# A change to a kernel

A Trainium2 kernel in raw Bass for eight cores. Each change is traced through the code before it is run; then its result is given, and at the end why.

## The inputs

From the reference program:

~~~python
kernel_name = 'mk_prb_d1_jaxref_1024_6d8bc7'
~~~

The reference program's inputs, by name, type and shape, before any split over the cores:

~~~text
L0_attn_x: float32 [8, 4096, 1024]
L0_attn_Wq: float32 [1024, 1024]
L0_attn_Wk: float32 [1024, 1024]
L0_attn_Wv: float32 [1024, 1024]
L0_attn_Wf: float32 [1024, 256]
L0_attn_g_norm_w: float32 [256]
L0_attn_Wo: float32 [1024, 1024]
L0_ffn_W_r: float32 [1024, 1024]
L0_ffn_W_k: float32 [1024, 1024]
L0_ffn_W_v: float32 [1024, 1024]
L0_ffn_mu_r: float32 [1024]
L0_ffn_mu_k: float32 [1024]
~~~

## The kernel

This version passes the check below. Parts that the changes do not touch are left out, as marked.

~~~python
import contextlib
import numpy as np
import ml_dtypes
import concourse.bass as bass
import concourse.mybir as mybir
from concourse.bass_utils import run_bass_kernel_spmd
F32 = mybir.dt.float32
BF16 = mybir.dt.bfloat16
AF = mybir.ActivationFunctionType
ALU = mybir.AluOpType
AX = mybir.AxisListType.X
EPS = 1e-5
SCALE = 0.0625
SEMS = (
    "d_const", "d_x0", "d_x1", "d_F0", "d_F1", "d_out0", "d_out1",
    "d_row", "d_lbc", "d_letc", "d_kT", "d_xT0", "d_xT1", "d_oT0", "d_oT1",
    "d_wq", "d_wk", "d_wrt", "d_wf", "d_wv", "d_wkt", "d_wvt0", "d_wvt1", "d_wo",
    "v_seq",
    "v_init",
    "v_ln",
    "v_mixr", "v_mixk",
# ... lines 22 to 35 left out
    "v_max",
    "v_wvt",
    "v_vf",
    "v_wo",
    "s_seq", "s_rstd", "s_q", "s_k", "s_r", "s_v", "s_kf", "s_ocp", "s_ssq", "s_rms",
    "s_e", "s_l", "s_lam", "s_gate", "s_sme", "s_xT",
    "g_xn", "g_kact",
    "t_q", "t_k", "t_r", "t_v", "t_kf", "t_vf", "t_wo", "t_f", "t_d",
    "t_A", "t_ST", "t_lg", "t_hk", "t_hv", "t_PtT", "t_B", "t_o", "t_xT",
)
EVAC = {"q": "s_q", "k": "s_k", "r": "s_r", "v": "s_v", "kf": "s_kf", "vf": "v_vf", "wo": "v_wo"}
# ... lines 47 to 54 stand in the diff
        order += [("kf", 4 * s + 1)]
        order += [("wo", p + 2), ("wo", p + 3)] if s else []
        order += [("kf", 4 * s + 2), ("kf", 4 * s + 3), ("v", 4 * s + 3)]
        order += [("vf", 4 * s + g) for g in range(4)]
    return order + [("wo", 4 * (ns - 1) + g) for g in range(4)]
class Waits:
    def __init__(self, engine):
        self.engine, self.seen = engine, {}
    def wait_ge(self, sem, value):
        if value > self.seen.get(sem, 0):
            self.seen[sem] = value
            self.engine.wait_ge(sem, value)
def build_program(T=4096):
    nc = bass.Bass("TRN2", target_bir_lowering=False, dynamic_dma_scratch_size=4096)
    NCH = T // 128
    NS = T // 256
    x_d = nc.dram_tensor("x", [T, 1024], F32, kind="ExternalInput").ap()
    w_d = {nm: nc.dram_tensor(nm, [1024, 1024], F32, kind="ExternalInput").ap()
           for nm in ("wq", "wk", "wv", "wo", "wrt", "wkt", "wvt")}
    w_d["wf"] = nc.dram_tensor("wf", [1024, 256], F32, kind="ExternalInput").ap()
    mur_d = nc.dram_tensor("mur", [128, 8], F32, kind="ExternalInput").ap()
    muk_d = nc.dram_tensor("muk", [128, 8], F32, kind="ExternalInput").ap()
    gnw_d = nc.dram_tensor("gnw", [256], F32, kind="ExternalInput").ap()
    identb_d = nc.dram_tensor("identb", [128, 128], BF16, kind="ExternalInput").ap()
    mask4_d = nc.dram_tensor("mask4", [128, 512], BF16, kind="ExternalInput").ap()
    utri_d = nc.dram_tensor("utri", [128, 128], BF16, kind="ExternalInput").ap()
    out_d = nc.dram_tensor("out", [T, 1024], F32, kind="ExternalOutput").ap()
    row_d = nc.dram_tensor("lamrow", [2, 512], F32).ap()
    es = contextlib.ExitStack()
    with es:
        def sb(name, shape, dt):
            return es.enter_context(nc.sbuf_tensor(name, shape, dt))
        def ps(name, shape, dt=F32):
            return es.enter_context(nc.psum_tensor(name, shape, dt))
        w_sb = {nm: sb(nm + "_sb", [128, 8192], BF16)
                for nm in ("wq", "wk", "wv", "wo", "wrt", "wkt", "wvt")}
        w_sb["wf"] = sb("wf_sb", [128, 2048], BF16)
        identb = sb("identb_sb", [128, 128], BF16)
        mask4 = sb("mask4_sb", [128, 512], BF16)
        utri = sb("utri_sb", [128, 128], BF16)
        mur = sb("mur_sb", [128, 8], F32)
        muk = sb("muk_sb", [128, 8], F32)
        gn = sb("gn_sb", [128, 256], F32)
        c_eps = sb("c_eps", [128, 1], F32)
        c_one = sb("c_one", [128, 1], F32)
        xnT = [sb("xnT0", [128, 8 * 272], BF16), sb("xnT1", [128, 8 * 272], BF16)]
# ... lines 101 to 108 stand in the diff
        xb = [sb("xb0", [128, 1024], F32), sb("xb1", [128, 1024], F32)]
        F_sb = [sb("F0", [128, 1024], F32), sb("F1", [128, 1024], F32)]
        t_r = sb("t_r", [128, 2048], F32)
        krelu = [sb("krelu0", [128, 512], BF16), sb("krelu1", [128, 512], BF16)]
        t_e = sb("t_e", [128, 512], F32)
        t_l = sb("t_l", [128, 512], F32)
        l_hi = sb("l_hi", [128, 512], BF16)
        l_lo = sb("l_lo", [128, 512], BF16)
        lam = sb("lam", [128, 512], F32)
        linv = sb("linv", [128, 512], F32)
        lbc = sb("lbc", [128, 512], F32)
# ... lines 120 to 122 left out
        kT = sb("kT", [128, 2048], BF16)
# ... lines 124 to 133 left out
        o_bf = [sb("o_bf0", [128, 1024], BF16), sb("o_bf1", [128, 1024], BF16)]
# ... lines 135 to 142 left out
        v3 = sb("v3", [128, 8], F32)
        rstd = sb("rstd", [128, 8], F32)
        osc = sb("osc", [128, 8], F32)
        ssm = sb("ssm", [128, 8], F32)
        negmax = sb("negmax", [128, 2], F32)
        pD = [ps("pD0", [128, 512]), ps("pD1", [128, 512]), ps("pD2", [128, 512])]
        pA = ps("pA", [128, 512])
        pL = ps("pL", [128, 512])
        pO = [ps("pO0", [128, 512]), ps("pO1", [128, 512])]
        pT = ps("pT", [128, 1024], BF16)
        S = {n: es.enter_context(nc.semaphore(n)) for n in SEMS}
# ... lines 154 to 159 stand in the diff
        def _(e):
            w = Waits(e)
            def load_x(s):
                for j in (0, 1):
                    w.wait_ge(S["g_xn"], 2 * (s - 1) + j + 1)
                    c = 2 * s + j
                    e.dma_start(out=xb[j][:], in_=x_d[c * 128:(c + 1) * 128, :]).then_inc(S["d_x%d" % j], 16)
            def last_gates(s):
                w.wait_ge(S["s_lam"], s + 1)
                e.dma_start(out=row_d[s % 2:s % 2 + 1, :], in_=lam[127:128, :]).then_inc(S["d_row"], 16)
                w.wait_ge(S["d_row"], 16 * (s + 1))
# ... lines 171 to 174 left out
                e.dma_start(out=letc[:, (s % 2) * 4:(s % 2) * 4 + 4],
                            in_=row_d[s % 2, :].rearrange("(a p) -> p a", p=128),
                            allow_slow_non_contiguous=True).then_inc(S["d_letc"], 16)
# ... lines 178 to 181 left out
            def tokens_by_feature(c):
                s, j = c // 2, c % 2
                w.wait_ge(S["g_xn"], c + 1)
                w.wait_ge(S["t_v"], 4 * (s - 1))
                w.wait_ge(S["v_mixk"], 9 * (s - 1))
                e.dma_start_transpose(out=xnT3[s % 2][:, :, 16 + j * 128:144 + j * 128],
                                      in_=xn_bf[:, j * 1024:(j + 1) * 1024]).then_inc(S["d_xT%d" % j], 16)
            def out_by_feature(c):
                j = c % 2
                w.wait_ge(S["v_osc"], 4 * c + 4)
                w.wait_ge(S["t_wo"], 2 * (c - 1))
                e.dma_start_transpose(out=oT[j][:].rearrange("p (i t) -> p i t", i=8), in_=o_bf[j][:]
                                      ).then_inc(S["d_oT%d" % j], 16)
            load_x(0)
# ... lines 196 to 214 stand in the diff
                    load_x(s + 2)
                last_gates(s)
                if s > 0:
                    store(2 * s - 2)
                    store(2 * s - 1)
            out_by_feature(2 * NS - 2)
            out_by_feature(2 * NS - 1)
            store(2 * NS - 2)
            store(2 * NS - 1)
            w.wait_ge(S["d_out0"], 16 * NS)
            w.wait_ge(S["d_out1"], 16 * NS)
        @blk.gpsimd
        def _(e):
            w = Waits(e)
            def load_w(nm):
                e.dma_start(out=w_sb[nm][:].rearrange("p (i c) -> p i c", i=8),
                            in_=w_d[nm].rearrange("(i p) c -> p i c", p=128)).then_inc(S["d_" + nm], 16)
# ... lines 232 to 240 stand in the diff
                                    op0=ALU.add, op1=ALU.mult).then_inc(S["g_xn"], 1)
            def square(s, g):
                n = 4 * s + g
                w.wait_ge(S["s_kf"], n + 1)
                w.wait_ge(S["t_vf"], 4 * s)
                e.tensor_tensor(out=kact[:, g * 512:(g + 1) * 512], in0=krelu[n % 2][:],
                                in1=krelu[n % 2][:], op=ALU.mult).then_inc(S["g_kact"], 1)
            def add_x(c):
                j = c % 2
                w.wait_ge(S["v_vf"], 2 * c + 2)
                e.dma_start(out=F_sb[j][:], in_=x_d[c * 128:(c + 1) * 128, :], accum_op=ALU.add
# ... lines 252 to 258 stand in the diff
                e.dma_start(out=w_sb["wvt"][:].rearrange("p (i c) -> p i c", i=8)[:, :, half],
# ... lines 260 to 272 stand in the diff
        def _(e):
            w = Waits(e)
            def free_bank(kind, i):
                n = PLACE[kind, i]
                if n >= 3:
                    before, i3 = ORDER[n - 3]
                    w.wait_ge(S[EVAC[before]], i3 + 1)
            def by_feature(kind, s, g, wt, src):
                free_bank(kind, 4 * s + g)
                bank = bank_of(kind, 4 * s + g)
                for t2 in (0, 1):
# ... lines 284 to 287 left out
                m.then_inc(S["t_" + kind], 1)
            def by_token(kind, i, h2, wt, src, ready=None):
                free_bank(kind, i)
                bank = bank_of(kind, i)
                for d in range(8):
                    if ready is not None:
                        w.wait_ge(ready[0], ready[1] + d // 2 + 1)
                    m = e.matmul(out=bank[:], lhsT=src(d),
                                 rhs=wt[:, d * 1024 + h2 * 512:d * 1024 + h2 * 512 + 512],
                                 start=(d == 0), stop=(d == 7))
# ... lines 298 to 306 stand in the diff
                by_feature("k", s, g, w_sb["wk"], lambda d: xnT3[s % 2][:, d, 16:272])
            def r(s, g):
                w.wait_ge(S["d_wrt"], 16)
                w.wait_ge(S["v_mixr"], 8 * s + 8)
                j = g // 2
                by_token("r", 4 * s + g, g % 2, w_sb["wrt"],
                         lambda d: xr[:, d * 256 + j * 128:d * 256 + j * 128 + 128])
            def v(s, g):
                w.wait_ge(S["d_wv"], 16)
                j = g // 2
                by_token("v", 4 * s + g, g % 2, w_sb["wv"],
                         lambda d: xnT3[s % 2][:, d, 16 + j * 128:144 + j * 128])
            def kf(s, g):
                w.wait_ge(S["d_wkt"], 16)
                w.wait_ge(S["v_mixk"], 9 * s + 8)
                by_feature("kf", s, g, w_sb["wkt"], lambda d: xk[:, d * 256:(d + 1) * 256])
            def vf(s, g):
                w.wait_ge(S["v_wvt"], 2 * (g % 2) + 2)
                j = g // 2
                by_token("vf", 4 * s + g, g % 2, w_sb["wvt"],
                         lambda d: kact[:, d * 256 + j * 128:d * 256 + j * 128 + 128],
                         ready=(S["g_kact"], 4 * s))
            def wo(c, h2):
                w.wait_ge(S["d_wo"], 16)
                w.wait_ge(S["d_oT%d" % (c % 2)], 16 * (c // 2 + 1))
                by_token("wo", 2 * c + h2, h2, w_sb["wo"],
                         lambda d: oT[c % 2][:, d * 128:(d + 1) * 128])
            def gates(s):
                w.wait_ge(S["d_wf"], 16)
                w.wait_ge(S["v_lg"], 2 * s)
                for j in (0, 1):
                    for d in range(8):
                        m = e.matmul(out=pL[:, j * 256:(j + 1) * 256],
                                     lhsT=xnT3[s % 2][:, d, 16 + j * 128:144 + j * 128],
                                     rhs=w_sb["wf"][:, d * 256:(d + 1) * 256],
# ... lines 342 to 345 left out
                w.wait_ge(S["v_hilo"], s + 1)
                e.matmul(out=pL[:], lhsT=utri[:], rhs=l_hi[:], start=True, stop=False)
                e.matmul(out=pL[:], lhsT=utri[:], rhs=l_lo[:], start=False, stop=True).then_inc(S["t_d"], 1)
            def scores(c):
                s, j = c // 2, c % 2
                w.wait_ge(S["s_k"], 4 * s + 4)
                if j == 0:
                    w.wait_ge(S["v_bm"], c)
                else:
                    w.wait_ge(S["v_am"], c)
# ... lines 356 to 367 stand in the diff
                                    identity=identb[:])
                m.then_inc(S["t_ST"], 1)
            def logits(c):
                s, j = c // 2, c % 2
                w.wait_ge(S["v_am"], c + 1)
                w.wait_ge(S["v_Sp"], s + 1)
                w.wait_ge(S["v_Hbf"], c)
                if j == 0:
                    w.wait_ge(S["s_lam"], s + 1)
                else:
                    w.wait_ge(S["v_lg"], c)
                for h in range(4):
                    lg = pL[:, j * 256 + h * 64:j * 256 + h * 64 + 64]
                    e.matmul(out=lg, lhsT=Am[j][:, h * 128:(h + 1) * 128],
# ... lines 382 to 388 stand in the diff
            def updates(c):
                s, j = c // 2, c % 2
                w.wait_ge(S["d_kT"], 16 * (s + 1))
                w.wait_ge(S["v_Sp"], s + 1)
                w.wait_ge(S["s_v"], 4 * s + 2 * j + 2)
                w.wait_ge(S["s_ocp"], 2 * c)
                for h in range(4):
                    for ii in (0, 1):
                        m = e.matmul(out=pO[0][:, (ii * 4 + h) * 64:(ii * 4 + h) * 64 + 64],
                                     lhsT=kT[:, (4 * h + 2 * ii + j) * 128:(4 * h + 2 * ii + j) * 128 + 128],
# ... lines 399 to 408 left out
            def weights_by_slot(c):
# ... lines 410 to 413 left out
                for n in (0, 1):
                    m = e.transpose(out=pT[:, n * 128:(n + 1) * 128], in_=Pt[j][:, n * 128:(n + 1) * 128],
                                    identity=identb[:])
                m.then_inc(S["t_PtT"], 1)
            def token_weights(c):
                s, j = c // 2, c % 2
                w.wait_ge(S["v_PtT"], 2 * c + 2)
                w.wait_ge(S["v_ST"], s + 1)
                if j == 0:
                    w.wait_ge(S["v_am"], c + 2)
                else:
                    w.wait_ge(S["v_bm"], c)
                for n in (0, 1):
                    m = e.matmul(out=pA[:, n * 256:(n + 1) * 256],
                                 lhsT=ST[:, (2 * j + n) * 128:(2 * j + n) * 128 + 128],
                                 rhs=PtTz[j][:, n * 256:(n + 1) * 256], start=True, stop=True)
                m.then_inc(S["t_B"], 1)
            def read_out(c):
                s, j = c // 2, c % 2
                w.wait_ge(S["v_bm"], c + 1)
                w.wait_ge(S["v_Hv"], 2 * c)
                w.wait_ge(S["v_G"], c + 1)
                w.wait_ge(S["v_Gv"], 2 * c + 2)
                for h in range(4):
                    region = pO[h // 2][:, (h % 2) * 256:(h % 2) * 256 + 256]
                    e.matmul(out=region, lhsT=Bm[:, h * 128:(h + 1) * 128],
                             rhs=v_sb[:, j * 1024 + h * 256:j * 1024 + h * 256 + 256],
                             start=True, stop=False)
                    m = e.matmul(out=region, lhsT=PtTz[j][:, h * 128:(h + 1) * 128],
                                 rhs=Hv[:, (h // 2) * 256:(h // 2) * 256 + 256], start=False, stop=True)
                    if h % 2 == 1:
                        m.then_inc(S["t_o"], 1)
            def first_tokens(c):
                w.wait_ge(S["d_const"], 16 * 6)
                w.wait_ge(S["g_xn"], c + 1)
# ... lines 449 to 477 stand in the diff
                v(s, 1)
                v(s, 2)
                decays(s)
                scores(c1)
                kf(s, 0)
                if old:
                    wo(c0 - 2, 0)
                    wo(c0 - 2, 1)
                slots_by_slot(s)
                kf(s, 1)
                if old:
                    wo(c0 - 1, 0)
                    wo(c0 - 1, 1)
# ... lines 491 to 497 left out
                token_weights(c0)
                vf(s, 1)
                read_out(c0)
# ... lines 501 to 503 left out
            last = 2 * NS - 1
            updates(last)
            weights_by_slot(last)
            token_weights(last)
            read_out(last)
            for c in (last - 1, last):
                wo(c, 0)
                wo(c, 1)
        @blk.vector
        def _(e):
            w = Waits(e)
            step = [0]
            def seq(inst):
                step[0] += 1
                inst.then_inc(S["v_seq"], 1)
            def after():
                w.wait_ge(S["v_seq"], step[0])
            def norm_stats(s):
                w.wait_ge(S["g_xn"], 2 * s)
                w.wait_ge(S["s_rstd"], s)
                for j in (0, 1):
                    w.wait_ge(S["d_x%d" % j], 16 * (s + 1))
                    for b in (0, 1):
                        seq(e.bn_stats(out=bst[:, 12 * j + 6 * b:12 * j + 6 * b + 6],
                                       in_=xb[j][:, b * 512:(b + 1) * 512]))
                after()
                for j in (0, 1):
                    seq(e.bn_aggr(out=mv[:, 2 * j:2 * j + 2], in_=bst[:, 12 * j:12 * j + 12]))
                after()
                e.tensor_scalar_mul(out=negm[:], in0=mv[:].rearrange("p (j n) -> p j n", j=2)[:, :, 0],
                                    scalar1=-1.0).then_inc(S["v_ln"], 1)
            def weights(c):
# ... lines 536 to 538 left out
                e.tensor_tensor(out=Pt[j][:], in0=sm_e[j], in1=lam[:, j * 256:(j + 1) * 256],
                                op=ALU.mult).then_inc(S["v_pt"], 1)
            def weights_by_slot(c):
# ... lines 542 to 544 left out
                for p in (0, 1):
                    dst = PtTz[j][p * 64:p * 64 + 64, :].rearrange("q (n t) -> q n t", n=4)[:, p::2, :]
                    m = e.tensor_copy(out=dst, in_=pT[p * 64:p * 64 + 64, 0:256].rearrange(
                        "q (n t) -> q n t", n=2))
                    m.then_inc(S["v_PtT"], 1)
            def mask_b(c):
                w.wait_ge(S["t_B"], c + 1)
                w.wait_ge(S["t_o"], 2 * c)
                e.scalar_tensor_tensor(out=Bm[:], in0=pA[:], scalar=-1.0, in1=mask4[:],
                                       op0=ALU.mult, op1=ALU.mult).then_inc(S["v_bm"], 1)
            def mask_a(c):
                j = c % 2
                w.wait_ge(S["t_A"], c + 1)
                w.wait_ge(S["t_lg"], c - 1)
                e.scalar_tensor_tensor(out=Am[j][:], in0=pA[:], scalar=-SCALE, in1=mask4[:],
                                       op0=ALU.mult, op1=ALU.mult).then_inc(S["v_am"], 1)
            def key_state(c):
                w.wait_ge(S["t_hk"], c + 1)
                w.wait_ge(S["v_Hbf"], c)
                e.tensor_tensor(out=G[:], in0=pO[0][:], in1=G[:], op=ALU.add).then_inc(S["v_G"], 1)
            def key_decay(c):
# ... lines 566 to 568 left out
                g3 = G[:].rearrange("p (ii m) -> p ii m", ii=2)
                seq(e.tensor_tensor(out=g3, in0=g3, in1=lbc[:, j * 256:(j + 1) * 256].unsqueeze(1)
                                    .to_broadcast([128, 2, 256]), op=ALU.mult))
                after()
                w.wait_ge(S["t_lg"], c + 1)
# ... lines 574 to 577 left out
            def value_state(c):
# ... lines 579 to 581 left out
                w.wait_ge(S["d_letc"], 16 * ((c - 1) // 2 + 1))
                for n in (0, 1):
                    half = slice(n * 256, (n + 1) * 256)
                    m = e.scalar_tensor_tensor(out=Gv[:, half], in0=Gv[:, half], scalar=last_gate(c + 3, n),
                                               in1=pO[1][:, half], op0=ALU.mult, op1=ALU.add)
                    m.then_inc(S["v_Gv"], 1)
            def value_state_bf(c):
                s = c // 2
                w.wait_ge(S["t_o"], 2 * c + 2)
                w.wait_ge(S["d_letc"], 16 * (s + 1))
                w.wait_ge(S["v_Gv"], 2 * c + 2)
                for n in (0, 1):
                    half = slice(n * 256, (n + 1) * 256)
                    m = e.tensor_scalar(out=Hv[:, half], in0=Gv[:, half], scalar1=last_gate(c, n),
                                        scalar2=-1.0, op0=ALU.mult, op1=ALU.mult)
                    m.then_inc(S["v_Hv"], 1)
            def weight_sums(c):
                j = c % 2
                w.wait_ge(S["s_sme"], c + 1)
                seq(e.reduce_sum(out=ssm[:, 4 * j:4 * j + 4],
                                 in_=sm_e[j].rearrange("p (h m) -> p h m", h=4), axis=AX))
                after()
                seq(e.reciprocal(out=rs[:, 4 * j:4 * j + 4], in_=ssm[:, 4 * j:4 * j + 4]))
            def mean_squares(s):
                after()
                seq(e.tensor_tensor(out=v2[:], in0=rs[:], in1=rs[:], op=ALU.mult))
                after()
                w.wait_ge(S["s_ssq"], 8 * s + 8)
                w.wait_ge(S["s_rms"], s)
                e.tensor_tensor(out=v3[:], in0=ssq[:], in1=v2[:], op=ALU.mult).then_inc(S["v_v3"], 1)
            def out_scale(s):
                w.wait_ge(S["s_rms"], s + 1)
                w.wait_ge(S["v_osc"], 8 * s)
                seq(e.tensor_tensor(out=osc[:], in0=rstd[:], in1=rs[:], op=ALU.mult))
                after()
            def normalize_out(c):
                j = c % 2
                for h in range(4):
                    hs = slice(h * 256, (h + 1) * 256)
                    e.scalar_tensor_tensor(out=o_bf[j][:, hs], in0=o_bf[j][:, hs],
# ... lines 622 to 630 stand in the diff
                                    op=ALU.subtract))
                after()
            def mix_r(s, tiles):
                w.wait_ge(S["t_r"], 4 * s)
                for i in tiles:
                    b = i * 256
                    m = e.scalar_tensor_tensor(out=xr[:, b:b + 256], in0=xk[:, b:b + 256],
# ... lines 638 to 643 stand in the diff
                    b = i * 256
                    e.scalar_tensor_tensor(out=xk[:, b:b + 256], in0=xk[:, b:b + 256],
                                           scalar=muk[:, i:i + 1], in1=xnT3[s % 2][:, i, 15:271],
                                           op0=ALU.mult, op1=ALU.add).then_inc(S["v_mixk"], 1)
                w.wait_ge(S["v_mixk"], 9 * s + 8)
                e.tensor_copy(out=xnT3[1 - s % 2][:, :, 15], in_=xnT3[s % 2][:, :, 271]).then_inc(S["v_mixk"], 1)
            def split_log(s):
                w.wait_ge(S["s_l"], s + 1)
                w.wait_ge(S["t_d"], s)
                seq(e.tensor_copy(out=l_hi[:], in_=t_l[:]))
                after()
                e.tensor_tensor(out=l_lo[:], in0=t_l[:], in1=l_hi[:], op=ALU.subtract
                                ).then_inc(S["v_hilo"], 1)
            def slots(s):
# ... lines 658 to 660 left out
                e.scalar_tensor_tensor(out=Sp[:], in0=t_e[:], scalar=1.0, in1=linv[:],
                                       op0=ALU.subtract, op1=ALU.mult).then_inc(S["v_Sp"], 1)
            def slots_by_slot(s):
                w.wait_ge(S["t_ST"], s + 1)
                w.wait_ge(S["t_B"], 2 * s)
                e.tensor_copy(out=ST[:], in_=pT[:, 0:512]).then_inc(S["v_ST"], 1)
            def logits(c):
                s, j = c // 2, c % 2
                w.wait_ge(S["t_lg"], c + 1)
# ... lines 670 to 672 left out
                e.tensor_tensor(out=sm_lg, in0=pL[:, j * 256:(j + 1) * 256],
                                in1=lam[:, j * 256:(j + 1) * 256], op=ALU.mult).then_inc(S["v_lg"], 1)
# ... lines 675 to 677 left out
            def gated_ffn(s, g):
# ... lines 679 to 682 left out
                e.scalar_tensor_tensor(out=F_sb[g // 2][:, g % 2 * 512:g % 2 * 512 + 512], in0=t_r[:, g * 512:(g + 1) * 512], scalar=1.0,
                                       in1=bank_of("vf", n)[:], op0=ALU.add, op1=ALU.mult
                                       ).then_inc(S["v_vf"], 1)
            def add_attention(c, h2):
# ... lines 687 to 690 left out
                e.tensor_tensor(out=f, in0=bank_of("wo", 2 * c + h2)[:], in1=f, op=ALU.add
                                ).then_inc(S["v_wo"], 1)
            def halve_wvt():
                for h2 in (0, 1):
                    w.wait_ge(S["d_wvt%d" % h2], 16)
                    for n in (0, 1):
                        t = w_sb["wvt"][:].rearrange("p (i c) -> p i c", i=8)[
                            :, n * 4:n * 4 + 4, h2 * 512:(h2 + 1) * 512]
                        e.tensor_scalar_mul(out=t, in0=t, scalar1=0.5).then_inc(S["v_wvt"], 1)
            for t, val in ((c_eps, EPS), (c_one, 1.0), (letc, 0.0), (G, 0.0), (Gv, 0.0), (Hbf, 0.0),
                           (Hv, 0.0), (PtTz[0], 0.0), (PtTz[1], 0.0)):
                seq(e.memset(t[:], val))
            seq(e.memset(xnT3[0][:, :, 15], 0.0))
# ... lines 704 to 709 stand in the diff
                if old:
                    weights(c0 - 1)
                mix_difference(s)
                if old:
                    weights_by_slot(c0 - 1)
# ... lines 715 to 729 stand in the diff
                    out_scale(s - 1)
                    normalize_out(c0 - 2)
                split_log(s)
                mask_a(c0)
                if old:
# ... lines 735 to 740 stand in the diff
                slots_by_slot(s)
                if old:
                    add_attention(c0 - 1, 0)
                    add_attention(c0 - 1, 1)
                logits(c0)
                key_state(c0)
                weights(c0)
                value_state(c0)
                weights_by_slot(c0)
                if s == 0:
                    halve_wvt()
# ... lines 752 to 760 left out
            last = 2 * NS - 1
# ... lines 762 to 767 left out
            mean_squares(NS - 1)
            out_scale(NS - 1)
# ... lines 770 to 775 left out
        def _(e):
            w = Waits(e)
            step = [0]
            def seq(inst):
                step[0] += 1
                inst.then_inc(S["s_seq"], 1)
            def after():
                w.wait_ge(S["s_seq"], step[0])
            def norm_rstd(s):
                w.wait_ge(S["v_init"], 1)
                w.wait_ge(S["v_ln"], s + 1)
                w.wait_ge(S["g_xn"], 2 * s)
                seq(e.activation(out=lnr[:], in_=mv[:].rearrange("p (j n) -> p j n", j=2)[:, :, 1],
                                 func=AF.Ln, bias=c_eps[:, 0:1]))
                after()
# ... lines 791 to 804 stand in the diff
                w.wait_ge(S["v_vf"], 4 * s)
                e.activation(out=t_r[:, g * 512:(g + 1) * 512], in_=bank_of("r", 4 * s + g)[:],
                             func=AF.Tanh, scale=0.5).then_inc(S["s_r"], 1)
            def v(s, g):
                w.wait_ge(S["t_v"], 4 * s + g + 1)
                w.wait_ge(S["t_o"], 4 * s)
                e.copy(out=v_sb[:, g * 512:(g + 1) * 512], in_=bank_of("v", 4 * s + g)[:]
                       ).then_inc(S["s_v"], 1)
            def kf(s, g):
                n = 4 * s + g
                w.wait_ge(S["t_kf"], n + 1)
                w.wait_ge(S["g_kact"], n - 1)
                w.wait_ge(S["s_ssq"], 8 * s)
                e.activation(out=krelu[n % 2][:], in_=bank_of("kf", n)[:], func=AF.Relu
# ... lines 819 to 828 left out
            def decays(s):
                w.wait_ge(S["t_d"], s + 1)
                w.wait_ge(S["v_pt"], 2 * s)
                w.wait_ge(S["d_row"], 16 * s)
                seq(e.activation(out=lam[:], in_=pL[:], func=AF.Exp))
                e.activation(out=linv[:], in_=pL[:], func=AF.Exp, scale=-1.0).then_inc(S["s_lam"], 1)
            def softmax_exp(c):
                j = c % 2
                w.wait_ge(S["v_max"], c + 1)
                w.wait_ge(S["v_pt"], c - 1)
                e.activation(out=sm_e[j], in_=sm_lg, func=AF.Exp, bias=negmax[:, j:j + 1]
                             ).then_inc(S["s_sme"], 1)
# ... lines 841 to 846 stand in the diff
                           ).then_inc(S["s_ocp"], 1)
            def squares(c):
                s, j = c // 2, c % 2
                w.wait_ge(S["s_ocp"], 2 * c + 2)
                w.wait_ge(S["v_v3"], s)
                w.wait_ge(S["g_kact"], 4 * s + 4)
                w.wait_ge(S["s_ssq"], 4 * c)
                for h in range(4):
                    hs = slice(h * 256, (h + 1) * 256)
                    e.activation(out=krelu[h // 2][:, h % 2 * 256:h % 2 * 256 + 256], in_=o_bf[j][:, hs], func=AF.Square,
                                 accum_out=ssq[:, 4 * j + h:4 * j + h + 1]).then_inc(S["s_ssq"], 1)
            def out_rstd(s):
                w.wait_ge(S["v_v3"], s + 1)
                w.wait_ge(S["v_osc"], 8 * s)
# ... lines 861 to 890 stand in the diff
                v(s, 2)
                decays(s)
                kf(s, 0)
                kf(s, 1)
                softmax_exp(c0)
                kf(s, 2)
                kf(s, 3)
                v(s, 3)
                read_out(c0)
                softmax_exp(c1)
                squares(c0)
            last = 2 * NS - 1
            read_out(last)
            squares(last)
            out_rstd(NS - 1)
    return nc
def _prep_inputs(inputs):
    f32 = np.float32
    x = np.ascontiguousarray(np.asarray(inputs["L0_attn_x"], dtype=f32))
    com = {
        "wq": np.ascontiguousarray(np.asarray(inputs["L0_attn_Wq"], f32)),
        "wk": np.ascontiguousarray(np.asarray(inputs["L0_attn_Wk"], f32)),
        "wv": np.ascontiguousarray(np.asarray(inputs["L0_attn_Wv"], f32)),
        "wf": np.ascontiguousarray(np.asarray(inputs["L0_attn_Wf"], f32)),
        "wo": np.ascontiguousarray(np.asarray(inputs["L0_attn_Wo"], f32)),
        "wrt": np.ascontiguousarray(np.asarray(inputs["L0_ffn_W_r"], f32).T),
        "wkt": np.ascontiguousarray(np.asarray(inputs["L0_ffn_W_k"], f32).T),
        "wvt": np.ascontiguousarray(np.asarray(inputs["L0_ffn_W_v"], f32).T),
        "mur": np.ascontiguousarray(np.asarray(inputs["L0_ffn_mu_r"], f32).reshape(8, 128).T),
# ... lines 920 to 939 left out
~~~

## The check

Each version is built for the chip and then run in the instruction-level simulator with its race detector on. The run must end, and the outputs must be finite and agree with the reference within bounds. A version can fail by a data race, a semaphore race, a deadlock, NaN or inf, wrong values, a read of memory that it has not written, or a refusal by the build. The simulator fills memory that was never written with NaN and refuses most reads of bytes that still belong to an earlier tile.

## Change 1, to the kernel above

~~~diff
--- before.py
+++ after.py
@@ -47,8 +47,10 @@
 def dense_order(ns):
     order = []
     for s in range(ns):
-        for kind in ("q", "k", "r"):
-            order += [(kind, 4 * s + g) for g in range(4)]
+        for t in {0: (0, 1), 1: ()}.get(s, (s,)):
+            for kind in ("q", "k"):
+                order += [(kind, 4 * t + g) for g in range(4)]
+        order += [("r", 4 * s + g) for g in range(4)]
         p = 4 * (s - 1)
         order += [("v", 4 * s), ("v", 4 * s + 1), ("v", 4 * s + 2), ("kf", 4 * s)]
         order += [("wo", p), ("wo", p + 1)] if s else []
@@ -101,8 +103,8 @@
         xnT3 = [t[:].rearrange("p (i t) -> p i t", i=8) for t in xnT]
         xr = sb("xr", [128, 2048], BF16)
         xk = sb("xk", [128, 2048], BF16)
-        q_sb = sb("q_sb", [128, 2048], BF16)
-        k_sb = sb("k_sb", [128, 2048], BF16)
+        q_buf = sb("q_sb", [128, 2048], BF16)
+        k_buf = sb("k_sb", [128, 2048], BF16)
         v_sb = sb("v_sb", [128, 2048], BF16)
         kact = sb("kact", [128, 2048], BF16)
         xn_bf = sb("xn_bf", [128, 2048], BF16)
@@ -154,6 +156,10 @@
         blk = es.enter_context(nc.Block())
         ORDER = dense_order(NS)
         PLACE = {kg: n for n, kg in enumerate(ORDER)}
+        def q_of(s):
+            return q_buf if s else w_sb["wo"][:, 0:2048]
+        def k_of(s):
+            return k_buf if s else w_sb["wo"][:, 2048:4096]
         def bank_of(kind, i):
             return pD[PLACE[kind, i] % 3]
         @blk.sync
@@ -196,19 +202,18 @@
             for csrc, cdst in [(identb_d, identb), (mur_d, mur), (muk_d, muk), (mask4_d, mask4),
                                (utri_d, utri), (gnw_d.partition_broadcast(128), gn)]:
                 e.dma_start(out=cdst[:], in_=csrc).then_inc(S["d_const"], 16)
-            w.wait_ge(S["d_wq"], 16)
             load_x(1)
             def keys_by_token(s):
                 w.wait_ge(S["s_k"], 4 * s + 4)
                 w.wait_ge(S["t_hk"], 2 * s)
-                e.dma_start_transpose(out=kT[:].rearrange("p (n f) -> p n f", n=16), in_=k_sb[:]
+                e.dma_start_transpose(out=kT[:].rearrange("p (n f) -> p n f", n=16), in_=k_of(s)[:]
                                       ).then_inc(S["d_kT"], 16)
             for s in range(NS):
                 keys_by_token(s)
                 if s > 0:
                     out_by_feature(2 * s - 2)
                     out_by_feature(2 * s - 1)
-                if s + 1 < NS:
+                if 0 < s < NS - 1:
                     tokens_by_feature(2 * s + 2)
                     tokens_by_feature(2 * s + 3)
                 if s + 2 < NS:
@@ -232,9 +237,9 @@
             def normalize(s):
                 w.wait_ge(S["s_rstd"], s + 1)
                 for j in (0, 1):
-                    w.wait_ge(S["d_xT%d" % j], 16 * (s - 1))
-                    if s == 1:
-                        w.wait_ge(S["t_xT"], j + 1)
+                    w.wait_ge(S["d_xT%d" % j], 16 * (s - 2))
+                    if s in (1, 2):
+                        w.wait_ge(S["t_xT"], 2 * (s - 1) + j + 1)
                     w.wait_ge(S["d_x%d" % j], 16 * (s + 1))
                     e.tensor_scalar(out=xn_bf[:, j * 1024:(j + 1) * 1024], in0=xb[j][:],
                                     scalar1=negm[:, j:j + 1], scalar2=lnr[:, j:j + 1],
@@ -252,7 +257,10 @@
                             ).then_inc(S["d_F%d" % j], 16)
             load_w("wq")
             normalize(0)
-            for nm in ("wk", "wrt", "wf", "wv", "wkt"):
+            load_w("wk")
+            load_w("wrt")
+            normalize(1)
+            for nm in ("wf", "wv", "wkt"):
                 load_w(nm)
             for h2 in (0, 1):
                 half = slice(h2 * 512, (h2 + 1) * 512)
@@ -260,13 +268,14 @@
                             in_=w_d["wvt"].rearrange("(i p) c -> p i c", p=128)[:, :, half]
                             ).then_inc(S["d_wvt%d" % h2], 16)
             for s in range(NS):
-                if s + 1 < NS:
+                if 0 < s < NS - 1:
                     normalize(s + 1)
-                if s == 0:
-                    w.wait_ge(S["d_letc"], 16)
-                    load_w("wo")
                 for g in range(4):
                     square(s, g)
+                if s == 0:
+                    w.wait_ge(S["t_lg"], 2)
+                    w.wait_ge(S["d_kT"], 16)
+                    load_w("wo")
                 add_x(2 * s)
                 add_x(2 * s + 1)
         @blk.tensor
@@ -298,9 +307,9 @@
                 m.then_inc(S["t_" + kind], 1)
             def q(s, g):
                 w.wait_ge(S["d_wq"], 16)
-                w.wait_ge(S["s_xT"], 2)
-                w.wait_ge(S["d_xT0"], 16 * s)
-                w.wait_ge(S["d_xT1"], 16 * s)
+                w.wait_ge(S["s_xT"], min(2 * s + 2, 4))
+                w.wait_ge(S["d_xT0"], 16 * (s - 1))
+                w.wait_ge(S["d_xT1"], 16 * (s - 1))
                 by_feature("q", s, g, w_sb["wq"], lambda d: xnT3[s % 2][:, d, 16:272])
             def k(s, g):
                 w.wait_ge(S["d_wk"], 16)
@@ -356,12 +365,12 @@
                 for h in range(4):
                     for ii in (0, 1):
                         o = (2 * h + ii) * 256 + j * 128
-                        m = e.matmul(out=pA[:, h * 128:(h + 1) * 128], lhsT=k_sb[:, o:o + 128],
-                                     rhs=q_sb[:, o:o + 128], start=(ii == 0), stop=(ii == 1))
+                        m = e.matmul(out=pA[:, h * 128:(h + 1) * 128], lhsT=k_of(s)[:, o:o + 128],
+                                     rhs=q_of(s)[:, o:o + 128], start=(ii == 0), stop=(ii == 1))
                 m.then_inc(S["t_A"], 1)
             def slots_by_slot(s):
                 w.wait_ge(S["v_PtT"], 4 * s)
-                w.wait_ge(S["s_xT"], 2)
+                w.wait_ge(S["s_xT"], 4)
                 w.wait_ge(S["v_Sp"], s + 1)
                 for n in range(4):
                     m = e.transpose(out=pT[:, n * 128:(n + 1) * 128], in_=Sp[:, n * 128:(n + 1) * 128],
@@ -382,7 +391,7 @@
                              rhs=Sp[:, j * 256 + h * 64:j * 256 + h * 64 + 64], start=True, stop=False)
                     for ii in (0, 1):
                         o = (2 * h + ii) * 256 + j * 128
-                        m = e.matmul(out=lg, lhsT=q_sb[:, o:o + 128],
+                        m = e.matmul(out=lg, lhsT=q_of(s)[:, o:o + 128],
                                      rhs=Hbf[:, (ii * 4 + h) * 64:(ii * 4 + h) * 64 + 64],
                                      start=False, stop=(ii == 1))
                 m.then_inc(S["t_lg"], 1)
@@ -449,29 +458,45 @@
                 w.wait_ge(S["s_xT"], c)
                 for i in range(8):
                     m = e.transpose(out=pT[:, i * 128:(i + 1) * 128],
-                                    in_=xn_bf[:, c * 1024 + i * 128:c * 1024 + i * 128 + 128],
+                                    in_=xn_bf[:, c % 2 * 1024 + i * 128:c % 2 * 1024 + i * 128 + 128],
                                     identity=identb[:])
                 m.then_inc(S["t_xT"], 1)
             first_tokens(0)
             first_tokens(1)
+            for t in (0, 1):
+                for g in range(4):
+                    q(t, g)
+                for g in range(4):
+                    k(t, g)
+                if t == 0:
+                    first_tokens(2)
+                    first_tokens(3)
             for s in range(NS):
                 c0, c1, old = 2 * s, 2 * s + 1, s > 0
-                q(s, 0)
+                if s > 1:
+                    q(s, 0)
                 if old:
                     updates(c0 - 1)
                     weights_by_slot(c0 - 1)
-                q(s, 1)
-                q(s, 2)
-                if old:
+                if s == 1:
+                    r(s, 0)
+                    r(s, 1)
                     token_weights(c0 - 1)
-                q(s, 3)
-                k(s, 0)
-                if old:
+                    r(s, 2)
                     read_out(c0 - 1)
-                for g in (1, 2, 3):
-                    k(s, g)
-                for g in range(4):
-                    r(s, g)
+                    r(s, 3)
+                elif s > 1:
+                    q(s, 1)
+                    q(s, 2)
+                    token_weights(c0 - 1)
+                    q(s, 3)
+                    k(s, 0)
+                    read_out(c0 - 1)
+                    for g in (1, 2, 3):
+                        k(s, g)
+                if s != 1:
+                    for g in range(4):
+                        r(s, g)
                 gates(s)
                 scores(c0)
                 v(s, 0)
@@ -622,9 +647,9 @@
                                            scalar=osc[:, 4 * j + h:4 * j + h + 1], in1=gn[:],
                                            op0=ALU.mult, op1=ALU.mult).then_inc(S["v_osc"], 1)
             def mix_difference(s):
-                w.wait_ge(S["s_xT"], 2)
-                w.wait_ge(S["d_xT0"], 16 * s)
-                w.wait_ge(S["d_xT1"], 16 * s)
+                w.wait_ge(S["s_xT"], min(2 * s + 2, 4))
+                w.wait_ge(S["d_xT0"], 16 * (s - 1))
+                w.wait_ge(S["d_xT1"], 16 * (s - 1))
                 w.wait_ge(S["t_kf"], 4 * s)
                 seq(e.tensor_tensor(out=xk[:].rearrange("p (i t) -> p i t", i=8),
                                     in0=xnT3[s % 2][:, :, 16:272], in1=xnT3[s % 2][:, :, 15:271],
@@ -638,6 +663,21 @@
                                                scalar=mur[:, i:i + 1], in1=xnT3[s % 2][:, i, 15:271],
                                                op0=ALU.mult, op1=ALU.add)
                     m.then_inc(S["v_mixr"], 1)
+            def mix_r_early(s):
+                w.wait_ge(S["s_xT"], 4)
+                w.wait_ge(S["t_r"], 4 * s)
+                w.wait_ge(S["v_mixk"], 9 * s)
+                for n in (0, 1):
+                    t = slice(4 * n, 4 * n + 4)
+                    seq(e.tensor_tensor(out=o_bf[n][:].rearrange("p (i t) -> p i t", i=4),
+                                        in0=xnT3[s % 2][:, t, 16:272], in1=xnT3[s % 2][:, t, 15:271],
+                                        op=ALU.subtract))
+                after()
+                for i in range(8):
+                    b = i % 4 * 256
+                    e.scalar_tensor_tensor(out=xr[:, i * 256:i * 256 + 256], in0=o_bf[i // 4][:, b:b + 256],
+                                           scalar=mur[:, i:i + 1], in1=xnT3[s % 2][:, i, 15:271],
+                                           op0=ALU.mult, op1=ALU.add).then_inc(S["v_mixr"], 1)
             def mix_k(s):
                 w.wait_ge(S["v_mixr"], 8 * s + 8)
                 for i in range(8):
@@ -704,6 +744,7 @@
             after()
             e.memset(krelu[0][:], 0.0).then_inc(S["v_init"], 1)
             norm_stats(0)
+            norm_stats(1)
             w.wait_ge(S["d_const"], 16 * 6)
             for s in range(NS):
                 c0, c1, old = 2 * s, 2 * s + 1, s > 0
@@ -715,15 +756,17 @@
                     key_state(c0 - 1)
                     value_state(c0 - 1)
                     key_decay(c0 - 1)
-                mix_r(s, range(0, 4))
+                if s != 1:
+                    mix_r(s, range(0, 4))
                 if old:
                     mask_b(c0 - 1)
-                mix_r(s, range(4, 8))
+                if s != 1:
+                    mix_r(s, range(4, 8))
                 if old:
                     value_state_bf(c0 - 1)
                     weight_sums(c0 - 1)
                 mix_k(s)
-                if s + 1 < NS:
+                if 0 < s < NS - 1:
                     norm_stats(s + 1)
                 if old:
                     mean_squares(s - 1)
@@ -735,6 +778,8 @@
                     normalize_out(c0 - 1)
                 mask_a(c1)
                 slots(s)
+                if s == 0:
+                    mix_r_early(1)
                 if old:
                     add_attention(c0 - 2, 0)
                     add_attention(c0 - 2, 1)
@@ -791,14 +836,16 @@
                 e.activation(out=lnr[:], in_=lnr[:], func=AF.Exp, scale=-0.5).then_inc(S["s_rstd"], 1)
             def q(s, g):
                 w.wait_ge(S["t_q"], 4 * s + g + 1)
-                w.wait_ge(S["t_lg"], 2 * s)
-                e.activation(out=q_sb[:, g * 512:(g + 1) * 512], in_=bank_of("q", 4 * s + g)[:],
+                if s > 1:
+                    w.wait_ge(S["t_lg"], 2 * s)
+                e.activation(out=q_of(s)[:, g * 512:(g + 1) * 512], in_=bank_of("q", 4 * s + g)[:],
                              func=AF.Silu).then_inc(S["s_q"], 1)
             def k(s, g):
                 w.wait_ge(S["t_k"], 4 * s + g + 1)
-                w.wait_ge(S["t_A"], 2 * s)
-                w.wait_ge(S["d_kT"], 16 * s)
-                e.activation(out=k_sb[:, g * 512:(g + 1) * 512], in_=bank_of("k", 4 * s + g)[:],
+                if s > 1:
+                    w.wait_ge(S["t_A"], 2 * s)
+                    w.wait_ge(S["d_kT"], 16 * s)
+                e.activation(out=k_of(s)[:, g * 512:(g + 1) * 512], in_=bank_of("k", 4 * s + g)[:],
                              func=AF.Silu).then_inc(S["s_k"], 1)
             def r(s, g):
                 w.wait_ge(S["t_r"], 4 * s + g + 1)
@@ -841,6 +888,7 @@
             def read_out(c):
                 j = c % 2
                 w.wait_ge(S["d_oT%d" % j], 16 * (c // 2))
+                w.wait_ge(S["v_mixr"], 16)
                 for half in (0, 1):
                     w.wait_ge(S["t_o"], 2 * c + half + 1)
                     e.copy(out=o_bf[j][:, half * 512:(half + 1) * 512], in_=pO[half][:]
@@ -861,30 +909,47 @@
                 seq(e.activation(out=rstd[:], in_=v3[:], func=AF.Ln, scale=1.0 / 256.0, bias=c_eps[:, 0:1]))
                 after()
                 e.activation(out=rstd[:], in_=rstd[:], func=AF.Exp, scale=-0.5).then_inc(S["s_rms"], 1)
+            def first_tokens(s):
+                for c in (2 * s, 2 * s + 1):
+                    w.wait_ge(S["t_xT"], c + 1)
+                    w.wait_ge(S["v_init"], 1)
+                    e.copy(out=xnT3[s][:, :, 16 + c % 2 * 128:144 + c % 2 * 128],
+                           in_=pT[:].rearrange("p (i t) -> p i t", i=8)).then_inc(S["s_xT"], 1)
             norm_rstd(0)
-            for c in (0, 1):
-                w.wait_ge(S["t_xT"], c + 1)
-                w.wait_ge(S["v_init"], 1)
-                e.copy(out=xnT3[0][:, :, 16 + c * 128:144 + c * 128],
-                       in_=pT[:].rearrange("p (i t) -> p i t", i=8)).then_inc(S["s_xT"], 1)
+            first_tokens(0)
+            for t in (0, 1):
+                for g in range(4):
+                    q(t, g)
+                if t == 0:
+                    norm_rstd(1)
+                for g in range(4):
+                    k(t, g)
+                if t == 0:
+                    first_tokens(1)
             for s in range(NS):
                 c0, c1, old = 2 * s, 2 * s + 1, s > 0
-                for g in range(4):
-                    q(s, g)
-                k(s, 0)
+                if s > 1:
+                    for g in range(4):
+                        q(s, g)
+                    k(s, 0)
+                if s == 1:
+                    r(s, 0)
+                    r(s, 1)
                 if old:
                     read_out(c0 - 1)
-                k(s, 1)
-                k(s, 2)
+                if s > 1:
+                    k(s, 1)
+                    k(s, 2)
                 if old:
                     squares(c0 - 1)
-                k(s, 3)
-                for g in range(4):
+                if s > 1:
+                    k(s, 3)
+                for g in range(2 if s == 1 else 0, 4):
                     r(s, g)
                 if old:
                     out_rstd(s - 1)
                 gate_log(s)
-                if s + 1 < NS:
+                if 0 < s < NS - 1:
                     norm_rstd(s + 1)
                 v(s, 0)
                 v(s, 1)
~~~

### Trace

1. Hunks in order.
 - `dense_order`: steps 0 and 1 put both q/k sets first; this drives `PLACE` and the banks `pD[n % 3]`.
 - `q_sb`/`k_sb` become `q_buf`/`k_buf`, same size. `q_of(0)`/`k_of(0)` are columns 0:2048 and 2048:4096 of `w_sb["wo"]`.
 - Sync: a `d_wq` wait goes, `keys_by_token` reads `k_of(s)`, and `tokens_by_feature` starts at chunk 4.
 - GpSimd: waits on `d_xT*` and `t_xT` shift, `normalize(1)` moves early, `load_w("wo")` moves behind the squares with waits on `t_lg` and `d_kT`.
 - Tensor: `s_xT`/`d_xT` counts, `xn_bf` index `c % 2`, a prologue for steps 0 and 1, a new step 1.
 - Vector: `mix_difference` counts, new `mix_r_early` using `o_bf`, `norm_stats(1)` early.
 - Scalar: conditional waits in q and k, `v_mixr` in `read_out`, a prologue, reordered step 1.

2. Bank order. ORDER begins q0-3, k0-3, q4-7, k4-7, r0-3, v0. Step 1 adds r4-7, v4, and so on; step 2 adds q8-11, k8-11, r8-11. Tensor issues q(0), k(0), q(1), k(1), then r(0,g); at step 1 it issues only r, and from step 2 it has the old form. Scalar evacuates in that order. For r0, `n - 3` is k5, so the wait is `s_k` ≥ 6. For r4, r5, r6 the predecessors are vf1, vf2, vf3; r7 follows r4 (`s_r` ≥ 5); v4 follows r5. The table and the issue agree.

3. Start-up. Does any queue wait in a circle? Vector runs `norm_stats(0)`, then `norm_stats(1)` needing `g_xn` ≥ 2, `s_rstd` ≥ 1 and `d_x` ≥ 32. `load_x(1)` needs `g_xn` ≥ 1 and 2, given by `normalize(0)`, which needs `norm_rstd(0)`. Constants are issued before `load_x(1)`, so the later `d_const` wait is met. Scalar's `norm_rstd(1)` stands between q(0) and k(0) and needs only `v_ln` ≥ 2 and `g_xn` ≥ 2. `normalize(1)` needs `s_rstd` ≥ 2 and `t_xT` ≥ 1, 2. Tensor's `first_tokens(2)` needs `g_xn` ≥ 3 and `s_xT` ≥ 2; `first_tokens(3)` needs `s_xT` ≥ 3, which scalar gives after k(0). The chain only runs forward.

4. `xn_bf`, `negm`, `lnr`, `pT`. `normalize(1)` overwrites `xn_bf` half j after `t_xT` ≥ j+1; `normalize(2)` after `t_xT` ≥ 3 and 4; `normalize(3)` after `d_xT` ≥ 16, and the first transposing DMA is now chunk 4 or 5, so 16 means step 2 has been read. `norm_rstd(1)` rewrites `lnr` after `g_xn` ≥ 2. Each `first_tokens(c)` transpose into `pT` waits `s_xT` ≥ c, and `slots_by_slot` waits for 4. Covered.

5. `xnT3[1]` for step 1. Scalar's `first_tokens(1)` writes columns 16 to 271 and raises `s_xT` to 4; q(1) and `mix_difference(1)` wait `min(4, 4)` = 4. Column 15 comes from the last copy of `mix_k(0)`, a disjoint write. `mix_r_early(1)` reads 15:271 after `v_mixk` ≥ 9, which counts that copy. At step 2 q waits `d_xT` ≥ 16, the first DMA on each semaphore. That DMA overwrites `xnT3[0]` after `t_v` ≥ 4 and `v_mixk` ≥ 9; gates(0) and the q/k reads precede the last v(0) on tensor. At step 3 the counts are 8 and 18; `mix_k(1)` follows `mix_r_early`. Closed.

6. The borrowed `wo` columns. Can `load_w("wo")` overwrite live data? q_of(0) is read by scores and logits of chunks 0 and 1; k_of(0) by scores and the kT DMA. `w.wait_ge(S["t_lg"], 2)` means logits(1) completed; it waited `v_am` ≥ 2, which waited `t_A` ≥ 2, so scores are finished. `w.wait_ge(S["d_kT"], 16)` ends the DMA read, 16 being the full count, as the Trainium skill's DMA page requires. First writes by scalar precede reads through `s_k` ≥ 4. `wo(0, …)` reads weights after `d_wo` ≥ 16. Closed.

7. Does that load deadlock? It follows `square(0,0..3)`, so vf(0,·) gets `g_kact` beforehand. logits(1) needs vector and scalar work of step 0, none of which needs `wo` or `add_x(0)` in the printed lines. The place of logits(1) in tensor's queue is left out, yet nothing printed there waits on the new load. The dropped `d_letc` wait guarded no byte of `wo`.

8. Unconditional q and k at step 1: `q_buf` and `k_buf` have no earlier user. At step 2 q waits `t_lg` ≥ 4 and k waits `t_A` ≥ 4 and `d_kT` ≥ 32, which cover step 1's readers. `keys_by_token(1)` waits `s_k` ≥ 8 and `t_hk` ≥ 2.

9. `mix_r_early`. Shapes: `o_bf[n]` 1024 columns as 4 × 256, matching `[:, t, 16:272]` with t of 4. The subtraction has the sign of `mix_difference`, and `i // 4`, `i % 4 * 256` pick the right tile. Both differences pass `after()` before being read. `xr` is free at `t_r` ≥ 4. Eight increments take `v_mixr` to 16, which r(1), `mix_k(1)` and `read_out` expect; `mix_r(1)` is skipped, so step 2 reaches 24. Operands are SBUF bf16, all starting at partition 0.

10. `o_bf` sharing. Scalar's `read_out(0)` waits `v_mixr` ≥ 16, so all eight scratch reads are finished. Does this block? `mix_r_early` stands after `slots(0)`, needing `s_xT` 4, `t_r` 4 and scalar's decays, all ahead of `read_out(0)` on scalar. No circle.

11. Step 1 interplay. Tensor: updates(1), `weights_by_slot(1)`, r(1,0), r(1,1), `token_weights(1)`, r(1,2), `read_out(1)`, r(1,3). Scalar: r(1,0), r(1,1), `read_out(1)`, `squares(1)`, r(1,2), r(1,3). Scalar's r(1,0) needs `v_vf` ≥ 4. In the passing order q(1,2) sat before `token_weights(1)` and needed vf3 evacuated, so that count does not depend on `token_weights(1)`. r(1,3) needs `s_r` ≥ 5, already raised. `read_out(1)` on scalar needs `t_o` ≥ 3, 4, with only r(1,2), on vf3's bank, before it. It moves.

12. Later loops. `normalize`, `norm_stats`, `norm_rstd` and `tokens_by_feature` share `0 < s < NS - 1`, so steps 2 to NS-1 are each produced once. `norm_stats(2)` needs `load_x(2)`, issued at sync step 0 after `g_xn` ≥ 3, 4. This fits the default NS = 16.

13. Weighing: no fault was found. The riskiest access is the `wo` load over live q and k, closed by the waits on `t_lg` ≥ 2 and `d_kT` ≥ 16; next is the `o_bf` scratch, closed by `v_mixr` ≥ 16. Remaining doubt lies in left-out vector and tensor lines. The forecast is a pass.

Verdict before the run: it passes the check (chance of passing: 85 in 100).

### Result

The version passed the check.

## Why change 1 passed

A near version deadlocked:

~~~text
DeadlockException: Deadlock detected!
simulate(): machine quiescent with 5 timeline(s) still parked — deadlock:
  Core 0: PE waits for DVE, DVE waits for PE.
  Core 0: PE is stuck at I-1452 (EventSemaphore, just before kernel.py:304): v_mixr (Sem127) is 12 and must be >= 16. DVE I-8931 (TensorScalarPtr, kernel.py:662) would add 1, but comes 2 instructions after I-8929, where DVE is stuck; 115 more instructions would add to it.
  Core 0: DVE is stuck at I-8929 (EventSemaphore, just before kernel.py:578): t_B (Sem180) is 1 and must be >= 2. PE I-1473 (Matmult, kernel.py:436) would add 1, but comes 21 instructions after I-1452, where PE is stuck; 30 more instructions would add to it.
[cut]
~~~

From that version to this one:

~~~diff
--- before.py
+++ after.py
@@ -664,4 +664,19 @@
                                                op0=ALU.mult, op1=ALU.add)
                     m.then_inc(S["v_mixr"], 1)
+            def mix_r_early(s):
+                w.wait_ge(S["s_xT"], 4)
+                w.wait_ge(S["t_r"], 4 * s)
+                w.wait_ge(S["v_mixk"], 9 * s)
+                for n in (0, 1):
+                    t = slice(4 * n, 4 * n + 4)
+                    seq(e.tensor_tensor(out=o_bf[n][:].rearrange("p (i t) -> p i t", i=4),
+                                        in0=xnT3[s % 2][:, t, 16:272], in1=xnT3[s % 2][:, t, 15:271],
+                                        op=ALU.subtract))
+                after()
+                for i in range(8):
+                    b = i % 4 * 256
+                    e.scalar_tensor_tensor(out=xr[:, i * 256:i * 256 + 256], in0=o_bf[i // 4][:, b:b + 256],
+                                           scalar=mur[:, i:i + 1], in1=xnT3[s % 2][:, i, 15:271],
+                                           op0=ALU.mult, op1=ALU.add).then_inc(S["v_mixr"], 1)
             def mix_k(s):
                 w.wait_ge(S["v_mixr"], 8 * s + 8)
@@ -742,8 +757,10 @@
                     value_state(c0 - 1)
                     key_decay(c0 - 1)
-                mix_r(s, range(0, 4))
+                if s != 1:
+                    mix_r(s, range(0, 4))
                 if old:
                     mask_b(c0 - 1)
-                mix_r(s, range(4, 8))
+                if s != 1:
+                    mix_r(s, range(4, 8))
                 if old:
                     value_state_bf(c0 - 1)
@@ -762,4 +779,6 @@
                 mask_a(c1)
                 slots(s)
+                if s == 0:
+                    mix_r_early(1)
                 if old:
                     add_attention(c0 - 2, 0)
@@ -870,4 +889,5 @@
                 j = c % 2
                 w.wait_ge(S["d_oT%d" % j], 16 * (c // 2))
+                w.wait_ge(S["v_mixr"], 16)
                 for half in (0, 1):
                     w.wait_ge(S["t_o"], 2 * c + half + 1)
~~~

The risky place is tensor's step 1, where `r(s, 0)` and `r(s, 1)` now precede `token_weights(c0 - 1)`. Each `r` waits for `v_mixr` ≥ 8·1 + 8 = 16. Vector's `mask_b(1)` waits for `t_B` ≥ 2, which `token_weights(1)` raises. If half of the second eight increments sat behind `mask_b(1)`, the two in-order queues would wait on each other.

The line that prevents it is `mix_r_early(1)`, called in step 0 after `slots(s)`, with `if s != 1:` removing both late `mix_r` calls. All 16 increments then stand ahead of `mask_b(1)` on vector.

The near version kept `mix_r(s, range(0, 4))` before `mask_b(c0 - 1)` and `mix_r(s, range(4, 8))` behind it. Its message shows this: `v_mixr` is 12 = 8 + 4, PE I-1452 needs 16; DVE I-8929 needs `t_B` 2 and has 1; the DVE increment I-8931 is behind I-8929, and the PE increment I-1473 is behind I-1452.

The rule comes from code and message: an engine stuck at a wait issues nothing behind it. The original kernel had the same split around `mask_b`, but its tensor order put `token_weights` and `read_out` before the `r` calls. Nothing here was run on a chip.

The trace in hindsight. The forecast was right. Step 9 came closest, counting `v_mixr` to 16 and skipping `mix_r(1)`. Step 11 ordered `r(1,0)` before `token_weights(1)` but tested only `v_vf`, bank and `t_o` waits; the `v_mixr`/`t_B` circle was never tested. Its "with only `r(1,2)`, on vf3's bank, before it" is false: `r(1,0)` and `r(1,1)`, with their wait for `v_mixr` ≥ 16, also stand before `read_out(1)` on tensor.

Step 9, "Operands are SBUF bf16", is false: the scalar operand `mur` is F32. Step 10, "all ahead of `read_out(0)` on scalar", is loose for `t_r`, which tensor raises; it holds because scalar's `r(0,3)` waits for `t_r` ≥ 4 ahead of `read_out(0)`.

Steps 7 and 11 rested partly on left-out lines; the pass settles both for deadlock in this run.

To carry over. When work on one engine is moved ahead of another block, pair every semaphore the moved work waits for with its producer's queue, and check that no increment it needs stands behind a wait on the block it overtook.
